# A change to a kernel

A Trainium2 kernel in raw Bass. Each change is traced through the code before it is run; then its result is given, and at the end why.

## The kernel

This version passes the check below. Parts that the changes do not touch are left out, as marked.

~~~python
from contextlib import ExitStack
import concourse.bass as bass
from concourse import mybir
P = 128
N = 1250
D = 512
NT = 10
LAST = N - (NT - 1) * P
KD = D // P
HEADS, DH = 8, 64
PAIRS = HEADS // 2
BLOCKS = [(0, 418), (418, 416), (834, 416)]
BW = 418
HID = 1024
KH = HID // P
EDGES = 40000
CE = 125
CP = 80
CJ = 4
NC = CP * CJ
WD = 32
NW = NT * P // WD
WPG = P // WD
WCOL = NT * WD
RING = 16
SPARE = 2
OHW = P + WCOL
USUAL = [-(-EDGES * min(WD, N - w * WD) // (N * CE)) + 1 for w in range(NW)]
FIRST = [sum(USUAL[:w]) for w in range(NW + 1)]
EXP = 16
DFF = 256
KF = DFF // P
EW = KD * DFF + KF * D
MAXT = 2 * N // P + EXP + 3
EPS = 1e-5
# ... lines 36 to 41 stand in the diff
    X = mybir.AxisListType.X
    xs = nc.dram_tensor("slots", [MAXT * P, D], f32, kind="Internal").ap()
    with ExitStack() as ctx:
        def sb(name, shape, dt=f32):
# ... lines 46 to 123 stand in the diff
        mask16 = sb("mask16", [P, NT * EXP], bf16)
        win_idx = sb("win_idx", [CP, NW])
        chunk_idx = sb("chunk_idx", [CP, CJ])
        chunk_neg = sb("chunk_neg", [CP, CJ])
        first5 = sb("first5", [CP, CJ])
# ... lines 129 to 131 left out
        bounds = sb("bounds", [1, NW, 2], i32)
# ... lines 133 to 136 left out
        below = sb("below", [P, EXP, EXP])
        eps_c = sb("eps_c", [P, 1])
        eps1 = sb("eps1", [P, 1])
# ... lines 140 to 144 left out
        mv = sb("mv", [P, NT, 2])
        std = sb("std", [P, NT])
        rstd = sb("rstd", [P, NT])
        gate = sb("gate", [P, 2, NT])
        slot = sb("slot", [P, 2, NT], i32)
# ... lines 150 to 159 stand in the diff
        xpad_ready, zeros_ready, pool_chain, consts_ready = (
            sem(s) for s in ("xpad_ready", "zeros_ready", "pool_chain", "consts_ready"))
        base_ready = sem("base_ready")
        dve_chain, var_ready, std_ready, xn_ready = (sem(s) for s in ("dve_chain", "var_ready", "std_ready", "xn_ready"))
        xnt_ps, xnt_saved = sem("xnt_ps"), sem("xnt_saved")
        proj_ps, proj_saved = sem("proj_ps"), sem("proj_saved")
        edge_ready, edge_ps, edge_saved, min_ps = (sem(s) for s in ("edge_ready", "edge_ps", "edge_saved", "min_ps"))
        marks_ready, mins_ps, mincol_ready, bounds_ready = (
            sem(s) for s in ("marks_ready", "mins_ps", "mincol_ready", "bounds_ready"))
        onehots_ready, onehots_used = sem("onehots_ready"), sem("onehots_used")
# ... lines 170 to 176 stand in the diff
            sem(s) for s in ("var2_ready", "std2_ready", "x2n_ready", "x2nt_ps", "x2nt_saved", "logit_ps"))
        shifted_ready, exp_ready, mask_ready, rank_ps, route_ready = (
            sem(s) for s in ("shifted_ready", "exp_ready", "mask_ready", "rank_ps", "route_ready"))
        gates_ready, gt_ps, gt_saved, gb_ps, gb_added = (
            sem(s) for s in ("gates_ready", "gt_ps", "gt_saved", "gb_ps", "gb_added"))
        scattered, w_ready = sem("scattered"), sem("w_ready")
        xg_in = [sem(f"xg_in{i}") for i in range(2)]
        xgt_ps = [sem(f"xgt_ps{i}") for i in range(2)]
        xgt_saved = [sem(f"xgt_saved{i}") for i in range(2)]
        h_ps = [sem(f"h_ps{i}") for i in range(2)]
        hb_ready = [sem(f"hb_ready{i}") for i in range(2)]
        hg_ready = [sem(f"hg_ready{i}") for i in range(2)]
        hgt_ps = [sem(f"hgt_ps{i}") for i in range(2)]
        hgt_saved = [sem(f"hgt_saved{i}") for i in range(2)]
        y_ps = [sem(f"y_ps{i}") for i in range(2)]
        y_saved = [sem(f"y_saved{i}") for i in range(2)]
        y_stored = [sem(f"y_stored{i}") for i in range(2)]
        yg_in = [sem(f"yg_in{t}") for t in range(NT)]
# ... lines 195 to 216 stand in the diff
            xv = x[0:(NT - 1) * P, :].rearrange("(t p) d -> p t d", p=P)
            sp.dma_start(xr[:, 0:5, :], xv[:, 0:5, :]).then_inc(x_in[0], 16)
            sp.dma_start(xr[:, 5:9, :], xv[:, 5:9, :]).then_inc(x_in[1], 16)
            sp.wait_ge(xpad_ready, 1)
# ... lines 221 to 251 stand in the diff
            n = sp.value_load(npair[0:1, 0:1], min_val=1, max_val=(MAXT - 1) // 2)
            with sp.Fori(0, n) as j:
                for a in range(2):
                    sp.wait_ge(xgt_ps[a], j + 1)
                    sp.dma_start(xg[:, a, :], xs[bass.ds((2 * j + 2 + a) * P, P), :]).then_inc(xg_in[a], 16)
                for a in range(2):
                    sp.wait_ge(y_saved[a], j + 2)
                    sp.dma_start(xs[bass.ds((2 * j + a) * P, P), :], y_sb[:, a, :]).then_inc(y_stored[a], 16)
            for a in range(2):
                sp.wait_ge(xg_in[a], 16 * (n + 1))
            for t in range(NT):
                sp.wait_ge(res_ready, t + 1)
                sp.dma_start(out[t * P:t * P + rows(t), :], xr[0:rows(t), t, :]).then_inc(stored, 16)
            sp.wait_ge(stored, 16 * NT)
        @block.gpsimd
        def _(pool):
            count = [0]
            def link(ins):
                count[0] += 1
                ins.then_inc(pool_chain, 1)
                pool.wait_ge(pool_chain, count[0])
            link(pool.memset(xr[96:P, NT - 1, :], 0.0))
# ... lines 274 to 281 stand in the diff
            pool.dma_start(eps_c[:, :], geps.partition_broadcast(P)).then_inc(eps_in, 16)
            pool.dma_start(b2_sb[:, :], eb2).then_inc(b2_in, 16)
            link(pool.memset(ident[:, :], 0.0))
            link(pool.affine_select(out=ident[:, :], in_=ident[:, :], compare_op=ALU.not_equal, fill=1.0,
                                    base=0, pattern=[[-1, P]], channel_multiplier=1))
            pool.sem_inc(consts_ready, 1)
            link(pool.memset(zeros, 0.0))
            pool.sem_inc(zeros_ready, 1)
# ... lines 290 to 303 left out
            ramp(win_idx[:, :], [[1, NW]])
            ramp(chunk_idx[:, :], [[1, CJ]], 0, CJ)
            ramp(chunk_neg[:, :], [[-1, CJ]], 0, -CJ)
            ramp(einv[:, :], [[-1, EXP]], EXP)
            ramp(thr[:, :], [[P, NT]])
# ... lines 309 to 319 stand in the diff
            for t in range(NT):
                for k in range(2):
                    pool.indirect_dma_start(
                        out=xs, out_offset=bass.IndirectOffsetOnAxis(ap=slot[0:rows(t), k, t:t + 1], axis=0),
                        in_=x2n[0:rows(t), t, :], in_offset=None).then_inc(scattered, 16)
            for e in range(EXP):
                pool.wait_ge(ew_in[e], 16)
                pool.sem_inc(w_ready, 1)
            n = pool.value_load(npair[0:1, 0:1], min_val=1, max_val=(MAXT - 1) // 2)
            for a in range(2):
                pool.wait_ge(y_stored[a], 16 * n + 16)
                pool.sem_inc(rows_stored, 1)
# ... lines 332 to 339 left out
        def _(act):
            copy = ACT.Copy
            for half in range(2):
                act.wait_ge(var_ready, half + 1)
                act.activation(std[:, 5 * half:5 * half + 5], std[:, 5 * half:5 * half + 5],
                               ACT.Sqrt).then_inc(std_ready, 1)
            for t in range(NT):
                act.wait_ge(xnt_ps, t + 1)
# ... lines 348 to 396 stand in the diff
                for o, n in BLOCKS:
                    act.wait_ge(hid_ps, g + 1)
                    act.activation(h_t[:, m, o:o + n], bank[g % 4][:, 0:n], ACT.Relu,
                                   bias=b1[:, m:m + 1]).then_inc(hid_saved, 1)
                    g += 1
            for t in range(NT):
# ... lines 403 to 407 left out
                act.activation(x2n_t[:, t % 2, :, :], bank[6][:, :].rearrange("p (k n) -> p k n", k=KD),
                               copy).then_inc(x2nt_saved, 1)
            act.wait_ge(shifted_ready, 1)
            act.activation(prob[:, :, :], logits[:, :, :], ACT.Exp).then_inc(exp_ready, 1)
# ... lines 412 to 417 stand in the diff
                               copy).then_inc(xgt_saved[a], 1)
            n = act.value_load(npair[0:1, 0:1], min_val=1, max_val=(MAXT - 1) // 2)
            with act.Fori(0, n) as j:
                for a in range(2):
                    act.wait_ge(hb_ready[a], j + 2)
                    act.activation(hg[:, a, :], hb[:, a, :], ACT.Gelu).then_inc(hg_ready[a], 1)
                for a in range(2):
                    act.wait_ge(xgt_ps[a], j + 2)
                    act.activation(xg_t[:, a, :, :], bank[4 + a][:, :].rearrange("p (k n) -> p k n", k=KD),
                                   copy).then_inc(xgt_saved[a], 1)
        @block.vector
        def _(dve):
            count = [0]
            def link(ins):
                count[0] += 1
                ins.then_inc(dve_chain, 1)
                dve.wait_ge(dve_chain, count[0])
            for half in range(2):
                for t in range(5 * half, 5 * half + 5):
# ... lines 437 to 440 left out
                    if t == NT - 1:
                        dve.wait_ge(x_in[2], 16)
                        dve.wait_ge(xpad_ready, 1)
# ... lines 444 to 467 left out
            dve.scalar_tensor_tensor(out=val_f, in0=val_f, scalar=float(WD), in1=off_i,
                                     op0=ALU.mult, op1=ALU.add).then_inc(edge_ready, 1)
# ... lines 470 to 479 left out
            dve.tensor_reduce(marks2, marks.rearrange("p a w j -> p (a w) j"), X, ALU.min).then_inc(marks_ready, 1)
            dve.wait_ge(mins_ps, 1)
            dve.tensor_reduce(mincol[:, :], bank[AW][0:2 * NW, 0:CP], X, ALU.min).then_inc(mincol_ready, 1)
# ... lines 483 to 488 left out
            dve.tensor_scalar(bounds[:, :, 1], minrow[:, NW:2 * NW], 1.0, None, ALU.add).then_inc(bounds_ready, 1)
            dve.wait_ge(edge_ps, 1)
            dve.tensor_copy(low[:, 0:NC].rearrange("p (c j) -> p j c", j=CJ),
                            bank[AW][0:CE, 0:NC].rearrange("p (j c) -> p j c", j=CJ)).then_inc(edge_saved, 1)
            dve.wait_ge(edge_ps, 2)
            link(dve.tensor_copy(val[:, 0:NC].rearrange("p (c j) -> p j c", j=CJ),
                                 bank[NB][0:CE, 0:NC].rearrange("p (j c) -> p j c", j=CJ)))
# ... lines 496 to 543 stand in the diff
                    dve.wait_ge(base_ready, NT)
                dve.wait_ge(mix_ps, t + 1)
                link(dve.tensor_tensor(xr[0:r, t, :], xr[0:r, t, :], bank[4 + t % 2][0:r, :], ALU.add))
                dve.sem_inc(x2_ready, 1)
                link(dve.bn_stats(stats[:, t, :], xr[:, t, :]))
# ... lines 549 to 552 left out
                if t == 0:
                    dve.wait_ge(hid_ps, KH * 3)
                dve.tensor_scalar(x2n[:, t, :], xr[:, t, :], mv[:, t, 0:1], rstd[:, t:t + 1],
                                  ALU.subtract, ALU.mult).then_inc(x2n_ready, 1)
# ... lines 557 to 565 left out
            dve.tensor_tensor(logits, logits, over_e(red), ALU.subtract).then_inc(shifted_ready, 1)
# ... lines 567 to 582 left out
            dve.sem_inc(mask_ready, 1)
            dve.tensor_tensor(tmp, oh1, over_e(gate[:, 0, :]), ALU.mult)
            link(dve.tensor_tensor(gates, oh2, over_e(gate[:, 1, :]), ALU.mult))
            link(dve.tensor_tensor(gates, gates, tmp, ALU.add))
            dve.sem_inc(gates_ready, 1)
            dve.wait_ge(rank_ps, 1)
            link(dve.tensor_copy(total, bank[3][:, 0:EXP]))
# ... lines 590 to 597 stand in the diff
                                   over_t(total), ALU.add))
            for k, oh in ((0, oh1), (1, oh2)):
                link(dve.tensor_tensor(tmp, oh, rank, ALU.mult))
                s_k = (sums_red, red3)[k]
# ... lines 602 to 611 left out
            dve.sem_inc(route_ready, 1)
            for t in range(NT):
                r = rows(t)
                dve.wait_ge(gb_ps, t + 1)
                dve.tensor_tensor(xr[0:r, t, :], xr[0:r, t, :], bank[2 + t % 2][0:r, :], ALU.add).then_inc(gb_added, 1)
            dve.wait_ge(eb1_in, 16)
            for a in range(2):
                dve.sem_inc(hb_ready[a], 1)
                dve.sem_inc(hgt_saved[a], 1)
                dve.sem_inc(y_saved[a], 1)
                dve.sem_inc(y_stored[a], 16)
            n = dve.value_load(npair[0:1, 0:1], min_val=1, max_val=(MAXT - 1) // 2)
            with dve.Fori(0, n) as j:
# ... lines 625 to 634 left out
                for a in range(2):
                    dve.wait_ge(y_ps[a], j + 1)
                    dve.wait_ge(y_stored[a], 16 * j + 16)
                    dve.tensor_copy(y_sb[:, a, :], bank[6 + a][:, :]).then_inc(y_saved[a], 1)
            for t in range(NT):
# ... lines 640 to 643 left out
                dve.scalar_tensor_tensor(out=xr[0:r, t, :], in0=yg[0:r, 1, t, :], scalar=gate[0:r, 1, t:t + 1],
                                         in1=xr[0:r, t, :], op0=ALU.mult, op1=ALU.add).then_inc(res_ready, 1)
        @block.tensor
        def _(pe):
            pe.sem_inc(spare_used, SPARE)
            pe.wait_ge(consts_ready, 2)
            for t in range(NT):
                pe.wait_ge(xn_ready, t + 1)
                if t >= 2:
                    pe.wait_ge(xnt_saved, t - 1)
                for k in range(KD):
                    ins = pe.transpose(bank[6 + t % 2][:, k * P:(k + 1) * P], xn[:, t, k * P:(k + 1) * P], ident[:, :])
# ... lines 656 to 679 stand in the diff
            pe.transpose(bank[NB][0:1, 0:CP], mincol[:, :], ident[0:CP, 0:CP]).then_inc(min_ps, 1)
            pe.wait_ge(bounds_ready, 1)
            pe.wait_ge(edge_ready, 2)
            for a, (bk, t) in enumerate(((AW, lo_f), (NB, val_f))):
                for jj in range(CJ):
                    ins = pe.transpose(bank[bk][0:CE, jj * CP:(jj + 1) * CP], t[:, jj * CE:(jj + 1) * CE],
# ... lines 686 to 692 stand in the diff
                if w:
                    pe.wait_ge(window_saved, w)
                def count_pair(of, at_slot, start, stop):
                    return pe.matmul(bank[AW][:, 0:WCOL], of[:, bass.ds(at_slot, P)], of[:, bass.ds(at_slot + P, WCOL)],
                                     start=start, stop=stop, skip_group_check=True)
                for k in range(USUAL[w]):
                    i = FIRST[w] + k
                    if k == USUAL[w] - 1:
                        with pe.If(lo + USUAL[w] < hi):
                            with pe.Fori(lo + USUAL[w], hi):
                                j = pe.snap(pairs, min_val=0, max_val=NW * NC)
                                pe.wait_ge(spare_ready, j + 1)
                                count_pair(spare, (j & (SPARE - 1)) * OHW, False, False).then_inc(spare_used, 1)
                                pe.reg_add(pairs, pairs, 1)
                    pe.wait_ge(onehots_ready, i + 1)
                    last = count_pair(ring, (i % RING) * OHW, k == 0, k == USUAL[w] - 1)
                    last.then_inc(onehots_used, 1)
            def neighbours(g, part):
                if part == 0:
                    pe.wait_ge(window_saved, WPG * (g + 1))
                    if g:
                        pe.wait_ge(rst_ready, g)
                for t in PARTS[part]:
                    ins = pe.matmul(bank[NB][:, :], a_t[:, g % 2, t, :], xn[:, t, :], start=(t == 0), stop=(t == NT - 1))
                if part == 2:
                    ins.then_inc(neigh_ps, 1)
            def turn(g):
                pe.wait_ge(rst_ready, g + 1)
                if g:
                    pe.wait_ge(rstt_saved, g)
                for k in range(KD):
# ... lines 724 to 753 stand in the diff
            g = 0
            for m in range(KH):
                for o, n in BLOCKS:
                    if g >= 4:
# ... lines 758 to 780 left out
            def route(t):
                pe.wait_ge(x2nt_saved, t + 1)
                for k in range(KD):
                    ins = pe.matmul(bank[7][:, t * EXP:(t + 1) * EXP], x2n_t[:, t % 2, k, :], rw_sb[:, k, :],
# ... lines 785 to 791 stand in the diff
            for t in range(NT + 2):
                if t < NT:
                    mix(t)
                if 0 <= t - 1 < NT:
# ... lines 796 to 808 left out
            for t in range(NT):
                if t >= 2:
                    pe.wait_ge(gt_saved, t - 1)
                pe.transpose(bank[t % 2][0:EXP, 0:P], gates[:, t, :], ident[:, :]).then_inc(gt_ps, 1)
# ... lines 813 to 883 left out
~~~

## The check

Each version is built for the chip and then run in the instruction-level simulator with its race detector on. The run must end, and the outputs must be finite and agree with the reference within bounds. A version can fail by a data race, a semaphore race, a deadlock, NaN or inf, wrong values, a read of memory that it has not written, or a refusal by the build. The simulator fills memory that was never written with NaN and refuses most reads of bytes that still belong to an earlier tile.

## Change 1, to the kernel above

~~~diff
--- before.py
+++ after.py
@@ -36,6 +36,7 @@
 SCALE = DH ** -0.5
 FAR = 1000.0
 def layer(nc, x, src, dst, wqkv, wo, bo, gw1, gb1, gw2, gb2, geps, rw, rb, ew, eb1, eb2, out):
+    f32r = mybir.dt.float32r
     f32, f16, bf16, i32 = mybir.dt.float32, mybir.dt.float16, mybir.dt.bfloat16, mybir.dt.int32
     ALU = mybir.AluOpType
     ACT = mybir.ActivationFunctionType
@@ -46,78 +47,91 @@
             return ctx.enter_context(nc.sbuf_tensor(name, shape, dt))
         def sem(name):
             return ctx.enter_context(nc.semaphore(name))
-        ARENA = 46080
-        arena = sb("arena", [P, ARENA])
-        def at(a, shape, dt=None, parts=P):
+        SLAB = 198848
+        SLAB_AT = -(-nc.sbuf_base // 32) * 32
+        arena = sb("arena", [P, SLAB // 4])
+        def at(a, shape, parts=P):
             n = 1
             for s in shape:
                 n *= s
-            v = arena[0:parts, a:a + n]
+            v = arena[0:parts, a // 4:a // 4 + n]
             if len(shape) == 2:
                 v = v.rearrange("p (a b) -> p a b", b=shape[1])
             if len(shape) == 3:
                 v = v.rearrange("p (a b c) -> p a b c", b=shape[1], c=shape[2])
             return v
-        xn = at(0, [NT, D])
-        zeros = at(5120, [D])
-        a_t = at(5120, [2, NT, P])
-        probs = at(7680, [2, 2, BW])
-        bias_b2, bias_bo = at(7680, [D]), at(7680 + D, [D])
-        ring = arena[0:CE, 9352:9352 + RING * OHW // 2].bitcast(f16)
-        E0 = 9352
-        src_i, dst_i = (arena[0:CP, E0 + a * 500:E0 + (a + 1) * 500].bitcast(i32) for a in (0, 1))
-        hi_i, lo_i, win_i, off_i = (arena[0:CP, E0 + a * 500:E0 + (a + 1) * 500].bitcast(i32)
-                                    for a in (2, 3, 4, 5))
-        lo_f = arena[0:CP, E0 + 3000:E0 + 3500]
-        val_f = arena[0:CP, 6200:6700]
-        marks = at(5700, [2, NW, CJ], parts=CP)
-        marks2 = arena[0:CP, 6020:6020 + 2 * NW]
-        spare = arena[0:CE, 12936:12936 + SPARE * OHW // 2].bitcast(f16)
-        rst = at(13384, [D])
+        def split_tensor(name, a, shape):
+            return nc.alloc_sbuf_tensor_at(name, [P] + shape, f32r, offset=SLAB_AT + a, align_bytes=8)
+        A_T, RINGB, VALB = 0, 10240, 24576
+        XN, RSTT, SET0 = 27216, 47696, 68176
+        SETB = 3 * 4 * N + 120
+        TMPK = SET0 + SETB
+        SET1 = 88416
+        PROBS = SET1 + SETB
+        NPB = 3
+        RSTB = PROBS + NPB * 2 * 4 * BW
+        SPAREB = RSTB + 4 * D
+        QT, KT, VT = 117408, 137408, 157888
+        xn = at(XN, [NT, D])
+        zeros = at(A_T, [D])
+        a_t = at(A_T, [2, NT, P])
+        marks = at(A_T + 2400, [2, NW, CJ], parts=CP)
+        marks2 = at(A_T + 3700, [2 * NW], parts=CP)
+        val_f = at(A_T + 4400, [500], parts=CP)
+        ring = at(RINGB, [RING * OHW // 2], parts=CE).bitcast(f16)
+        src_i, dst_i, hi_i, lo_i, win_i, off_i = (
+            at(RINGB + 2000 * a, [500], parts=CP).bitcast(i32) for a in range(6))
+        lo_f = at(RINGB + 12000, [500], parts=CP)
         NCP = NC + max(USUAL)
-        val = arena[0:CE, 13896:13896 + NCP]
-        low = arena[0:CE, 14226:14226 + NCP]
-        xn_t = at(14848, [KD, NT * P])
-        rst_t = at(14848, [KD, NT * P])
-        w1 = at(19968, [KD, HID])
-        q_t = at(24576, [PAIRS, N])
-        k_t = at(29696, [PAIRS, NT * P])
-        v = at(34816, [NT, D])
-        h_t = at(29696, [KH, N])
-        w_qkv = at(39936, [KD, 3 * D])
-        w2 = at(39936, [KH, D])
-        w_o = at(44032, [KD, D])
-        E_BASE = 4096
-        b1_all = arena[:, 0:EXP * DFF]
-        R0 = E_BASE + 4 * EW
+        val = at(VALB, [NCP], parts=CE)
+        low = at(VALB + 4 * NCP, [NCP], parts=CE)
+        xn_t = at(RSTT, [KD, NT * P])
+        rst_t = at(RSTT, [KD, NT * P])
+        k_hl = [split_tensor(f"k_hl{i}", b, [N]) for i, b in enumerate((SET0, SET1))]
+        q_hi = [split_tensor(f"q_hi{i}", b + 4 * N, [N]) for i, b in enumerate((SET0, SET1))]
+        q_lo = [split_tensor(f"q_lo{i}", b + 8 * N, [N]) for i, b in enumerate((SET0, SET1))]
+        k_lo = split_tensor("k_lo", TMPK, [N])
+        p_hi = split_tensor("p_hi", PROBS, [NPB, BW])
+        p_lo = split_tensor("p_lo", PROBS + NPB * 4 * BW, [NPB, BW])
+        rst = at(RSTB, [D])
+        spare = at(SPAREB, [SPARE * OHW // 2], parts=CE).bitcast(f16)
+        q_t = at(QT, [PAIRS, N])
+        k_t = at(KT, [PAIRS, NT * P])
+        v_hl = split_tensor("v_hl", VT, [NT, HEADS, 2, DH])
+        w_qkv = at(SET1, [KD, 3 * D])
+        w1 = at(SET0, [KD, HID])
+        w2 = at(SET1, [KH, D])
+        w_o = at(SET1 + KH * D * 4, [KD, D])
+        h_t = at(KT, [KH, N])
+        xr = at(VT + NT * D * 4, [NT, D])
+        E_BASE = 16384 // 4
+        b1_all = at(0, [EXP * DFF])
+        x2n = at(57344, [NT, D])
+        x2n_t = at(77824, [2, KD, P])
+        R0 = 81920
         def small(k, *shape):
-            return at(R0 + 160 * k, list(shape))
+            return at(R0 + 640 * k, list(shape))
         logits, prob, tmp, oh1, oh2, rank, gates = (small(k, NT, EXP) for k in range(7))
-        total = at(R0 + 1120, [EXP])
-        many = at(R0 + 1140, [EXP, NT])
-        ntile = at(R0 + 1300, [EXP])
-        tstart = at(R0 + 1316, [EXP])
-        tend = at(R0 + 1332, [EXP])
-        cum = at(R0 + 1350, [EXP, EXP])
-        red = at(R0 + 1606, [NT])
-        red2 = at(R0 + 1616, [NT])
-        red3 = at(R0 + 1626, [NT])
-        sums_red = at(R0 + 1636, [NT])
-        tef = at(R0 + 1650, [MAXT])
-        tcmp = at(R0 + 160 * 0, [MAXT, EXP])
-        x2n = at(18432, [NT, D])
-        x2n_t = at(23552, [2, KD, P])
-        S = 36864
+        tcmp = at(R0, [MAXT, EXP])
+        total = at(R0 + 4480, [EXP])
+        ntile = at(R0 + 4544, [EXP])
+        tstart = at(R0 + 4608, [EXP])
+        tend = at(R0 + 4672, [EXP])
+        red, red2, red3, sums_red = (at(R0 + 4736 + 40 * k, [NT]) for k in range(4))
+        tef = at(R0 + 4896, [MAXT])
+        many = at(R0 + 5056, [EXP, NT])
+        S = 147456
         xg = at(S, [2, D])
-        xg_t = at(S + 1024, [2, KD, P])
-        hb = at(S + 2048, [2, DFF])
-        hg = at(S + 2560, [2, DFF])
-        hg_t = at(S + 3072, [2, KF, P])
-        y_sb = at(S + 3584, [2, D])
-        gates_t = arena[0:EXP, S + 4608:S + 4608 + NT * P]
+        xg_t = at(S + 4096, [2, KD, P])
+        hb = at(S + 8192, [2, DFF])
+        hg = at(S + 10240, [2, DFF])
+        hg_t = at(S + 12288, [2, KF, P])
+        y_sb = at(S + 14336, [2, D])
+        gates_t = at(S + 18432, [NT * P], parts=EXP)
         yg = at(0, [2, NT, D])
-        xr = sb("xr", [P, NT, D])
         ident = sb("ident", [P, P])
+        cum = sb("cum", [P, EXP, EXP])
+        bias_b2, bias_bo = sb("bias_b2", [P, D]), sb("bias_bo", [P, D])
         iota16 = sb("iota16", [P, WCOL], f16)
         tri = sb("tri", [P, P], bf16)
         ones = sb("ones", [P, P], bf16)
@@ -150,10 +164,11 @@
         te = sb("te", [P, MAXT], i32)
         npair = sb("npair", [P, 1], i32)
         bank = [ctx.enter_context(nc.psum_tensor(f"bank{i}", [P, 512], f32)) for i in range(8)]
-        AV, AW, NB, TR = 4, 5, 6, 7
+        NQB, AV, AW, NB, TR = 3, 3, 5, 6, 7
         x_in = [sem(f"x_in{i}") for i in range(3)]
         edges_in, bias_in, b1_in, rw_in, rb_in, b2_in, eps_in = (
             sem(s) for s in ("edges_in", "bias_in", "b1_in", "rw_in", "rb_in", "b2_in", "eps_in"))
+        x_again = sem("x_again")
         wqkv_in, w1_in, w2_in, wo_in, eb1_in = (sem(s) for s in ("wqkv_in", "w1_in", "w2_in", "wo_in", "eb1_in"))
         ew_in = [sem(f"ew_in{e}") for e in range(EXP)]
         zero_filled = sem("zero_filled")
@@ -170,7 +185,11 @@
         spare_ready, spare_used = sem("spare_ready"), sem("spare_used")
         window_saved = sem("window_saved")
         neigh_ps, rst_ready, rstt_ps, rstt_saved = (sem(s) for s in ("neigh_ps", "rst_ready", "rstt_ps", "rstt_saved"))
-        qk_ps, probs_ready, av_step, av_saved = (sem(s) for s in ("qk_ps", "probs_ready", "av_step", "av_saved"))
+        qk_ps, p_hi_ready, p_lo_ready, av_step, av_half, av_saved = (
+            sem(s) for s in ("qk_ps", "p_hi_ready", "p_lo_ready", "av_step", "av_half", "av_saved"))
+        v_hi_ready, v_lo_ready = sem("v_hi_ready"), sem("v_lo_ready")
+        head_split = sem("head_split")
+        head_ready = [sem(f"head_ready{h}") for h in range(HEADS)]
         hid_ps, hid_saved = sem("hid_ps"), sem("hid_saved")
         mix_ps, x2_ready = sem("mix_ps"), sem("x2_ready")
         var2_ready, std2_ready, x2n_ready, x2nt_ps, x2nt_saved, logit_ps = (
@@ -195,22 +214,29 @@
         rows_stored, res_ready, stored = sem("rows_stored"), sem("res_ready"), sem("stored")
         def rows(t):
             return LAST if t == NT - 1 else P
-        steps = [(p, b, t) for p in range(PAIRS) for b in range(len(BLOCKS)) for t in range(NT)]
+        projections = [(which, p, b) for p in range(PAIRS) for which in ("k", "q") for b in range(len(BLOCKS))]
+        NPROJ = len(projections)
+        steps = [(h, b, t) for h in range(HEADS) for b in range(len(BLOCKS)) for t in range(NT)]
         NS = len(steps)
-        between = [[] for _ in range(NS)]
+        SPH = len(BLOCKS) * NT
+        EVERY = 5.6
+        pe_after, act_after, dve_after = ([[] for _ in range(NS + 12)] for _ in range(3))
         for w in range(NW):
-            s = 1 + (w * 11) // 4
-            between[s].append(("window", w))
+            done = int(w * EVERY) + 6
+            for k in range(USUAL[w]):
+                dve_after[int(w * EVERY + k * EVERY / USUAL[w])].append(("pair", w, k))
+            dve_after[done].append(("spare", w))
+            pe_after[done].append(("window", w))
+            act_after[done + 2].append(("window", w))
             if w % WPG == WPG - 1:
                 g = w // WPG
                 for part in range(3):
-                    between[min(s + part, NS - 1)].append(("sum", g, part))
-                between[min(s + 4, NS - 1)].append(("turn", g))
+                    pe_after[done + 2 + part].append(("sum", g, part))
+                dve_after[done + 5].append(("sum", g))
+                pe_after[done + 6].append(("turn", g))
+                act_after[done + 8].append(("turn", g))
         PARTS = [range(0, 4), range(4, 7), range(7, 10)]
-        def register_loop(eng, name, first):
-            r = eng.alloc_register(name)
-            eng.reg_mov(r, first)
-            return r
+        assert max(s for s in range(NS + 12) if pe_after[s]) < NS - 2
         block = ctx.enter_context(nc.Block())
         @block.sync
         def _(sp):
@@ -221,31 +247,38 @@
             sp.dma_start(xr[0:LAST, NT - 1, :], x[(NT - 1) * P:N, :]).then_inc(x_in[2], 16)
             for k in range(KD):
                 sp.dma_start(w_qkv[:, k, :], wqkv[:, k, :]).then_inc(wqkv_in, 16)
-            sp.dma_start(w1[:, :, :], gw1).then_inc(w1_in, 16)
             sp.wait_ge(zeros_ready, 1)
             sp.dma_start(xs.rearrange("(t p) d -> p t d", p=P),
                          zeros.unsqueeze(1).to_broadcast([P, MAXT, D])).then_inc(zero_filled, 16)
-            sp.wait_ge(proj_ps, 2 * KD * 3 + NT)
-            sp.dma_start(w2[:, :, :], gw2).then_inc(w2_in, 16)
-            sp.dma_start(w_o[:, :, :], wo).then_inc(wo_in, 16)
+            for h in range(HEADS):
+                own, other = slice(DH * (h % 2), DH * (h % 2) + DH), slice(DH - DH * (h % 2), 2 * DH - DH * (h % 2))
+                sp.wait_ge(head_split, h + 1)
+                for to, of in ((k_hl[h % 2], k_lo), (q_hi[h % 2], q_hi[h % 2]), (q_lo[h % 2], q_lo[h % 2])):
+                    sp.dma_start(to[other, :].bitcast(f32), of[own, :].bitcast(f32)).then_inc(head_ready[h], 16)
+            sp.wait_ge(qk_ps, SPH * (HEADS - 1))
+            sp.wait_ge(head_ready[HEADS - 1], 48)
+            sp.dma_start(w1[:, :, :], gw1).then_inc(w1_in, 16)
             def expert(e):
                 sp.dma_start(arena[:, E_BASE + e * EW:E_BASE + (e + 1) * EW], ew[e]).then_inc(ew_in[e], 16)
             sp.wait_ge(rstt_ps, NT)
             sp.wait_ge(av_step, NS)
+            sp.dma_start(xr[:, 0:9, :], xv).then_inc(x_again, 16)
+            sp.wait_ge(xpad_ready, 2)
+            sp.dma_start(xr[0:LAST, NT - 1, :], x[(NT - 1) * P:N, :]).then_inc(x_again, 16)
+            sp.dma_start(w2[:, :, :], gw2).then_inc(w2_in, 16)
+            sp.dma_start(w_o[:, :, :], wo).then_inc(wo_in, 16)
+            sp.dma_start(b1_all, eb1.partition_broadcast(P)).then_inc(eb1_in, 16)
+            expert(0)
             sp.wait_ge(base_ready, NT)
-            sp.dma_start(b1_all, eb1.partition_broadcast(P)).then_inc(eb1_in, 16)
-            for e in range(4):
+            for e in (1, 2):
                 expert(e)
             sp.wait_ge(hid_ps, KH * 3)
-            for e in (5, 6):
+            for e in (3, 4):
                 expert(e)
             sp.wait_ge(mix_ps, NT)
-            for e in range(10, EXP):
+            for e in range(9, EXP):
                 expert(e)
             sp.wait_ge(scattered, 16 * 2 * NT)
-            sp.wait_ge(gt_ps, NT)
-            for e in (4, 7, 8, 9):
-                expert(e)
             sp.wait_ge(zero_filled, 16)
             for a in range(2):
                 sp.dma_start(xg[:, a, :], xs[a * P:(a + 1) * P, :]).then_inc(xg_in[a], 16)
@@ -274,8 +307,8 @@
             pool.sem_inc(xpad_ready, 1)
             pool.dma_start(dst_i, dst.rearrange("(p n) -> p n", p=CP)).then_inc(edges_in, 16)
             pool.dma_start(src_i, src.rearrange("(p n) -> p n", p=CP)).then_inc(edges_in, 16)
-            pool.dma_start(bias_b2, gb2.partition_broadcast(P)).then_inc(bias_in, 16)
-            pool.dma_start(bias_bo, bo.partition_broadcast(P)).then_inc(bias_in, 16)
+            pool.dma_start(bias_b2[:, :], gb2.partition_broadcast(P)).then_inc(bias_in, 16)
+            pool.dma_start(bias_bo[:, :], bo.partition_broadcast(P)).then_inc(bias_in, 16)
             pool.dma_start(b1[:, :], gb1).then_inc(b1_in, 16)
             pool.dma_start(rw_sb[:, :, :], rw).then_inc(rw_in, 16)
             pool.dma_start(rb_sb[:, :], rb.partition_broadcast(P)).then_inc(rb_in, 16)
@@ -309,11 +342,28 @@
             ramp(tidx[:, :], [[1, MAXT]])
             pool.sem_inc(consts_ready, 1)
             pool.wait_ge(bias_in, 32)
-            link(pool.tensor_tensor(bias_b2, bias_b2, bias_bo, ALU.add))
-            for t in range(NT):
-                pool.wait_ge(xn_ready, t + 1)
+            link(pool.tensor_tensor(bias_b2[:, :], bias_b2[:, :], bias_bo[:, :], ALU.add))
+            for h in range(HEADS):
+                p, own, i = h // 2, slice(DH * (h % 2), DH * (h % 2) + DH), h % 2
+                pool.wait_ge(proj_saved, 6 * (p + 1))
+                if h >= 1:
+                    pool.wait_ge(head_ready[h - 1], 48)
+                if h >= 2:
+                    pool.wait_ge(qk_ps, SPH * (h - 1))
+                if h == 1:
+                    pool.wait_ge(proj_ps, NPROJ + NT)
+                link(pool.tensor_copy(k_hl[i][own, :], k_t[own, p, 0:N]))
+                link(pool.tensor_tensor(k_lo[own, :], k_t[own, p, 0:N], k_hl[i][own, :].bitcast(f32), ALU.subtract))
+                link(pool.tensor_copy(q_hi[i][own, :], q_t[own, p, :]))
+                link(pool.tensor_tensor(q_lo[i][own, :], q_t[own, p, :], q_hi[i][own, :].bitcast(f32), ALU.subtract))
+                pool.sem_inc(head_split, 1)
+            pool.wait_ge(av_step, NS)
+            link(pool.memset(xr[96:P, NT - 1, :], 0.0))
+            pool.sem_inc(xpad_ready, 1)
+            pool.wait_ge(x_again, 32)
+            for t in range(NT):
                 link(pool.tensor_tensor(xr[:, t, :], xr[:, t, :], xn[:, t, :], ALU.add))
-                link(pool.tensor_tensor(xr[:, t, :], xr[:, t, :], bias_b2, ALU.add))
+                link(pool.tensor_tensor(xr[:, t, :], xr[:, t, :], bias_b2[:, :], ALU.add))
                 pool.sem_inc(base_ready, 1)
             pool.wait_ge(route_ready, 1)
             pool.wait_ge(zero_filled, 16)
@@ -348,49 +398,50 @@
                 act.activation(xn_t[:, :, t * P:(t + 1) * P],
                                bank[6 + t % 2][:, :].rearrange("p (k n) -> p k n", k=KD),
                                copy).then_inc(xnt_saved, 1)
-            g = 0
-            for m in range(2 * KD):
-                for o, n in BLOCKS:
-                    act.wait_ge(proj_ps, g + 1)
-                    dst_t = q_t if m < KD else k_t
-                    act.activation(dst_t[:, m % KD, o:o + n], bank[g % 6][:, 0:n], copy).then_inc(proj_saved, 1)
-                    g += 1
-            for t in range(NT):
+            for g, (which, p, b) in enumerate(projections):
+                o, n = BLOCKS[b]
                 act.wait_ge(proj_ps, g + 1)
-                act.activation(v[:, t, :], bank[g % 6][:, :], copy).then_inc(proj_saved, 1)
-                g += 1
-            def save_attention(p, b):
+                if which == "k":
+                    act.activation(k_t[:, p, o:o + n], bank[g % 5][:, 0:n], copy).then_inc(proj_saved, 1)
+                else:
+                    act.activation(q_t[:, p, o:o + n], bank[g % 5][:, 0:n], copy, scale=SCALE).then_inc(proj_saved, 1)
+            for t in range(NT):
+                act.wait_ge(proj_ps, NPROJ + t + 1)
+                act.activation(v_hl[:, t, :, 0, :], bank[(NPROJ + t) % 5][:, :].rearrange("p (h d) -> p h d", h=HEADS),
+                               copy).then_inc(v_hi_ready, 1)
+            def save_attention(m):
+                h, b = m // 3, m % 3
                 o, n = BLOCKS[b]
-                act.wait_ge(av_step, NT * (p * 3 + b + 1))
-                act.activation(q_t[:, p, o:o + n], bank[AV][:, 0:n], copy).then_inc(av_saved, 1)
-            act.wait_ge(base_ready, NT)
-            turned = 0
-            for s, (p, b, t) in enumerate(steps):
+                act.wait_ge(av_step, NT * (m + 1))
+                act.activation(q_t[DH * (h % 2):DH * (h % 2) + DH, h // 2, o:o + n], bank[AV + m % 2][0:DH, 0:n],
+                               copy).then_inc(av_half, 1)
+            for s, (h, b, t) in enumerate(steps):
                 n = BLOCKS[b][1]
                 kt = rows(t)
                 act.wait_ge(qk_ps, s + 1)
-                if s >= 2:
-                    act.wait_ge(av_step, s - 1)
-                for h in range(2):
-                    ins = act.activation(probs[0:kt, s % 2, h, 0:n], bank[2 * (s % 2) + h][0:kt, 0:n],
-                                         ACT.Relu, scale=SCALE)
-                ins.then_inc(probs_ready, 1)
-                if s and s % NT == 0:
-                    save_attention(*steps[s - 1][0:2])
-                if s:
-                    for what in between[s - 1]:
-                        if what[0] == "turn":
-                            turned += 1
-                            act.wait_ge(rstt_ps, turned)
-                            act.activation(rst_t[:, :, (turned - 1) * P:turned * P],
-                                           bank[TR][:, :].rearrange("p (k n) -> p k n", k=KD),
-                                           copy).then_inc(rstt_saved, 1)
-            save_attention(PAIRS - 1, 2)
-            while turned < NT:
-                turned += 1
-                act.wait_ge(rstt_ps, turned)
-                act.activation(rst_t[:, :, (turned - 1) * P:turned * P],
-                               bank[TR][:, :].rearrange("p (k n) -> p k n", k=KD), copy).then_inc(rstt_saved, 1)
+                if s >= NPB:
+                    act.wait_ge(av_step, s - NPB + 1)
+                if s == 0:
+                    act.wait_ge(proj_ps, NPROJ + NT)
+                act.activation(p_hi[0:kt, s % NPB, 0:n], bank[s % NQB][0:kt, 0:n], ACT.Relu).then_inc(p_hi_ready, 1)
+                if s > NT and s % NT == 1:
+                    save_attention(s // NT - 1)
+                for what, i in act_after[s]:
+                    if what == "window":
+                        act.wait_ge(onehots_used, FIRST[i + 1])
+                        g = i // WPG
+                        if i % WPG == 0 and g >= 2:
+                            act.wait_ge(neigh_ps, g - 1)
+                        if i == 0:
+                            act.wait_ge(zero_filled, 16)
+                        act.activation(a_t[:, g % 2, :, (i % WPG) * WD:(i % WPG + 1) * WD],
+                                       bank[AW][:, 0:WCOL].rearrange("p (b d) -> p b d", b=NT),
+                                       copy).then_inc(window_saved, 1)
+                    else:
+                        act.wait_ge(rstt_ps, i + 1)
+                        act.activation(rst_t[:, :, i * P:(i + 1) * P],
+                                       bank[TR][:, :].rearrange("p (k n) -> p k n", k=KD), copy).then_inc(rstt_saved, 1)
+            save_attention(HEADS * 3 - 1)
             act.wait_ge(b1_in, 16)
             g = 0
             for m in range(KH):
@@ -412,6 +463,9 @@
             for t in range(NT):
                 act.wait_ge(gt_ps, t + 1)
                 act.activation(gates_t[:, t * P:(t + 1) * P], bank[t % 2][0:EXP, 0:P], copy).then_inc(gt_saved, 1)
+            act.wait_ge(scattered, 16 * 2 * NT)
+            for e in range(5, 9):
+                act.dma_start(arena[:, E_BASE + e * EW:E_BASE + (e + 1) * EW], ew[e]).then_inc(ew_in[e], 16)
             for a in range(2):
                 act.wait_ge(xgt_ps[a], 1)
                 act.activation(xg_t[:, a, :, :], bank[4 + a][:, :].rearrange("p (k n) -> p k n", k=KD),
@@ -496,48 +550,64 @@
             dve.sem_inc(edge_saved, 1)
             dve.wait_ge(eps_in, 16)
             link(dve.tensor_scalar_add(eps1[:, :], eps_c[:, :], 1.0))
-            dve.wait_ge(bounds_ready, 1)
-            dve.wait_ge(zero_filled, 16)
             dve.memset(val[:, NC:NCP], -1e6)
             link(dve.memset(low[:, NC:NCP], 0.0))
-            pairs = register_loop(dve, "dve_pairs", 0)
+            dve.wait_ge(bounds_ready, 1)
+            for t in range(NT):
+                dve.wait_ge(v_hi_ready, t + 1)
+                dve.tensor_tensor(v_hl[:, t, :, 1, :], bank[(NPROJ + t) % 5][:, :].rearrange("p (h d) -> p h d", h=HEADS),
+                                  v_hl[:, t, :, 0, :].bitcast(f32), ALU.subtract).then_inc(v_lo_ready, 1)
+            pairs = dve.alloc_register("dve_pairs")
+            dve.reg_mov(pairs, 0)
+            chunks = {}
             def onehots(to, at_slot, c, ready):
                 dve.tensor_scalar(to[:, bass.ds(at_slot, P)], iota16[0:CE, 0:P],
                                   low[:, bass.ds(c, 1)], None, ALU.is_equal)
                 dve.tensor_scalar(to[:, bass.ds(at_slot + P, WCOL)], iota16[0:CE, :],
                                   val[:, bass.ds(c, 1)], None, ALU.is_equal).then_inc(ready, 1)
-            def sums(g):
-                dve.wait_ge(neigh_ps, g + 1)
-                if g >= 1:
-                    dve.wait_ge(rstt_ps, g)
-                dve.scalar_tensor_tensor(out=rst, in0=xn[:, g, :], scalar=eps1[:, 0:1], in1=bank[NB][:, :],
-                                         op0=ALU.mult, op1=ALU.add).then_inc(rst_ready, 1)
-            for w in range(NW):
-                if w:
-                    link(dve.tensor_scalar(val, val, float(-WCOL), None, ALU.add))
-                lo = dve.value_load(bounds[0:1, w, 0:1], min_val=0, max_val=NC - 1)
-                hi = dve.value_load(bounds[0:1, w, 1:2], min_val=1, max_val=NC)
-                for k in range(USUAL[w]):
-                    i = FIRST[w] + k
-                    if i >= RING:
-                        dve.wait_ge(onehots_used, i - RING + 1)
-                    onehots(ring, (i % RING) * OHW, lo + k, onehots_ready)
-                with dve.If(lo + USUAL[w] < hi):
-                    with dve.Fori(lo + USUAL[w], hi) as c:
-                        i = dve.snap(pairs, min_val=0, max_val=NW * NC)
-                        dve.wait_ge(spare_used, i + 1)
-                        onehots(spare, (i & (SPARE - 1)) * OHW, c, spare_ready)
-                        dve.reg_add(pairs, pairs, 1)
-                g = w // WPG
-                dve.wait_ge(onehots_used, FIRST[w + 1])
-                if w % WPG == 0 and g >= 2:
-                    dve.wait_ge(neigh_ps, g - 1)
-                o = (w % WPG) * WD
-                dve.tensor_copy(a_t[:, g % 2, :, o:o + WD],
-                                bank[AW][:, 0:WCOL].rearrange("p (b d) -> p b d", b=NT)).then_inc(window_saved, 1)
-                if w % WPG == 0 and g >= 1:
-                    sums(g - 1)
-            sums(NT - 1)
+            def do(what, i, k=0):
+                if what == "pair":
+                    if k == 0:
+                        if i:
+                            link(dve.tensor_scalar(val, val, float(-WCOL), None, ALU.add))
+                        chunks[i] = dve.value_load(bounds[0:1, i, 0:1], min_val=0, max_val=NC - 1)
+                    q = FIRST[i] + k
+                    if q >= RING:
+                        dve.wait_ge(onehots_used, q - RING + 1)
+                    onehots(ring, (q % RING) * OHW, chunks[i] + k, onehots_ready)
+                elif what == "spare":
+                    lo = chunks[i]
+                    hi = dve.value_load(bounds[0:1, i, 1:2], min_val=1, max_val=NC)
+                    with dve.If(lo + USUAL[i] < hi):
+                        with dve.Fori(lo + USUAL[i], hi) as c:
+                            q = dve.snap(pairs, min_val=0, max_val=NW * NC)
+                            dve.wait_ge(spare_used, q + 1)
+                            onehots(spare, (q & (SPARE - 1)) * OHW, c, spare_ready)
+                            dve.reg_add(pairs, pairs, 1)
+                else:
+                    dve.wait_ge(neigh_ps, i + 1)
+                    if i >= 1:
+                        dve.wait_ge(rstt_ps, i)
+                    dve.scalar_tensor_tensor(out=rst, in0=xn[:, i, :], scalar=eps1[:, 0:1], in1=bank[NB][:, :],
+                                             op0=ALU.mult, op1=ALU.add).then_inc(rst_ready, 1)
+            def add_attention(m):
+                h, b = m // 3, m % 3
+                o, n = BLOCKS[b]
+                to = q_t[DH * (h % 2):DH * (h % 2) + DH, h // 2, o:o + n]
+                dve.wait_ge(av_half, m + 1)
+                dve.tensor_tensor(to, to, bank[AV + m % 2][DH:P, 0:n], ALU.add).then_inc(av_saved, 1)
+            for s, (h, b, t) in enumerate(steps):
+                n = BLOCKS[b][1]
+                kt = rows(t)
+                dve.wait_ge(p_hi_ready, s + 1)
+                dve.scalar_tensor_tensor(out=p_lo[0:kt, s % NPB, 0:n], in0=bank[s % NQB][0:kt, 0:n], scalar=0.0,
+                                         in1=p_hi[0:kt, s % NPB, 0:n].bitcast(f32), op0=ALU.max,
+                                         op1=ALU.subtract).then_inc(p_lo_ready, 1)
+                if s > NT and s % NT == 2:
+                    add_attention(s // NT - 1)
+                for what in dve_after[s]:
+                    do(*what)
+            add_attention(HEADS * 3 - 1)
             for t in range(NT):
                 r = rows(t)
                 if t == 0:
@@ -590,8 +660,8 @@
             link(dve.tensor_tensor(many, total.unsqueeze(2).to_broadcast([P, EXP, NT]),
                                    thr[:, :].unsqueeze(1).to_broadcast([P, EXP, NT]), ALU.is_gt))
             link(dve.tensor_reduce(ntile, many, X, ALU.add))
-            link(dve.tensor_tensor(cum, ntile.unsqueeze(1).to_broadcast([P, EXP, EXP]), below[:, :, :], ALU.mult))
-            link(dve.tensor_reduce(tstart, cum, X, ALU.add))
+            link(dve.tensor_tensor(cum[:, :, :], ntile.unsqueeze(1).to_broadcast([P, EXP, EXP]), below[:, :, :], ALU.mult))
+            link(dve.tensor_reduce(tstart, cum[:, :, :], X, ALU.add))
             dve.tensor_tensor(tend, tstart, ntile, ALU.add)
             link(dve.tensor_scalar(total, tstart, float(P), None, ALU.mult))
             link(dve.tensor_tensor(rank, bank[2][:, 0:NT * EXP].rearrange("p (t e) -> p t e", e=EXP),
@@ -656,24 +726,16 @@
                 ins.then_inc(xnt_ps, 1)
             pe.wait_ge(xnt_saved, NT)
             pe.wait_ge(wqkv_in, 16 * KD)
-            g = 0
-            for m in range(2 * KD):
-                for o, n in BLOCKS:
-                    if g >= 6:
-                        pe.wait_ge(proj_saved, g - 5)
-                    for k in range(KD):
-                        ins = pe.matmul(bank[g % 6][:, 0:n], w_qkv[:, k, m * P:(m + 1) * P], xn_t[:, k, o:o + n],
-                                        start=(k == 0), stop=(k == KD - 1))
-                    ins.then_inc(proj_ps, 1)
-                    g += 1
-            for t in range(NT):
-                pe.wait_ge(proj_saved, g - 5)
+            for g, (which, p, b) in enumerate(projections):
+                o, n = BLOCKS[b]
+                c = (D if which == "k" else 0) + p * P
+                if g >= 5:
+                    pe.wait_ge(proj_saved, g - 4)
                 for k in range(KD):
-                    ins = pe.matmul(bank[g % 6][:, :], xn_t[:, k, t * P:(t + 1) * P], w_qkv[:, k, 2 * D:3 * D],
+                    ins = pe.matmul(bank[g % 5][:, 0:n], w_qkv[:, k, c:c + P], xn_t[:, k, o:o + n],
                                     start=(k == 0), stop=(k == KD - 1))
                 ins.then_inc(proj_ps, 1)
-                g += 1
-            pe.wait_ge(proj_saved, g)
+            pe.wait_ge(proj_saved, NPROJ)
             pe.wait_ge(marks_ready, 1)
             pe.transpose(bank[AW][0:2 * NW, 0:CP], marks2, ident[0:CP, 0:CP]).then_inc(mins_ps, 1)
             pe.wait_ge(mincol_ready, 1)
@@ -686,7 +748,16 @@
                                        ident[0:CP, 0:CP])
                 ins.then_inc(edge_ps, 1)
             pe.wait_ge(edge_saved, 2)
-            pairs = register_loop(pe, "pe_pairs", 0)
+            for t in range(NT):
+                if t >= 5:
+                    pe.wait_ge(v_lo_ready, t - 4)
+                for k in range(KD):
+                    ins = pe.matmul(bank[(NPROJ + t) % 5][:, :], xn_t[:, k, t * P:(t + 1) * P], w_qkv[:, k, 2 * D:3 * D],
+                                    start=(k == 0), stop=(k == KD - 1))
+                ins.then_inc(proj_ps, 1)
+            pe.wait_ge(v_lo_ready, NT)
+            pairs = pe.alloc_register("pe_pairs")
+            pe.reg_mov(pairs, 0)
             def window(w):
                 lo = pe.value_load(bounds[0:1, w, 0:1], min_val=0, max_val=NC - 1)
                 hi = pe.value_load(bounds[0:1, w, 1:2], min_val=1, max_val=NC)
@@ -724,30 +795,35 @@
                     ins = pe.transpose(bank[TR][:, k * P:(k + 1) * P], rst[:, k * P:(k + 1) * P], ident[:, :])
                 ins.then_inc(rstt_ps, 1)
             def scores(s):
-                p, b, t = steps[s]
+                h, b, t = steps[s]
                 o, n = BLOCKS[b]
                 kt = rows(t)
-                if s >= 2:
-                    pe.wait_ge(probs_ready, s - 1)
-                for h in range(2):
-                    ins = pe.matmul(bank[2 * (s % 2) + h][0:kt, 0:n], k_t[DH * h:DH * h + DH, p, t * P:t * P + kt],
-                                    q_t[DH * h:DH * h + DH, p, o:o + n], start=True, stop=True)
+                if s >= NQB:
+                    pe.wait_ge(p_lo_ready, s - NQB + 1)
+                if s % SPH == 0:
+                    pe.wait_ge(head_split, h + 1)
+                    pe.wait_ge(head_ready[h], 48)
+                for first, q in ((True, q_hi), (False, q_lo)):
+                    ins = pe.matmul(bank[s % NQB][0:kt, 0:n], k_hl[h % 2][:, t * P:t * P + kt], q[h % 2][:, o:o + n],
+                                    start=first, stop=not first)
                 ins.then_inc(qk_ps, 1)
             scores(0)
-            for s, (p, b, t) in enumerate(steps):
-                if s + 1 < NS:
-                    scores(s + 1)
+            scores(1)
+            for s, (h, b, t) in enumerate(steps):
+                if s + 2 < NS:
+                    scores(s + 2)
                 n = BLOCKS[b][1]
                 kt = rows(t)
-                pe.wait_ge(probs_ready, s + 1)
-                if t == 0 and s:
-                    pe.wait_ge(av_saved, s // NT)
-                for h in range(2):
-                    c = (2 * p + h) * DH
-                    ins = pe.matmul(bank[AV][DH * h:DH * h + DH, 0:n], v[0:kt, t, c:c + DH], probs[0:kt, s % 2, h, 0:n],
-                                    start=(t == 0), stop=(t == NT - 1))
-                ins.then_inc(av_step, 1)
-                for what in between[s]:
+                m = s // NT
+                if t == 0 and m >= 2:
+                    pe.wait_ge(av_saved, m - 1)
+                pe.wait_ge(p_hi_ready, s + 1)
+                pe.matmul(bank[AV + m % 2][:, 0:n], v_hl[0:kt, t, h, :, :], p_hi[0:kt, s % NPB, 0:n],
+                          start=(t == 0), stop=False)
+                pe.wait_ge(p_lo_ready, s + 1)
+                pe.matmul(bank[AV + m % 2][:, 0:n], v_hl[0:kt, t, h, :, :], p_lo[0:kt, s % NPB, 0:n],
+                          start=False, stop=(t == NT - 1)).then_inc(av_step, 1)
+                for what in pe_after[s]:
                     {"window": window, "sum": neighbours, "turn": turn}[what[0]](*what[1:])
             pe.wait_ge(rstt_saved, NT)
             pe.wait_ge(w1_in, 16)
@@ -785,7 +861,7 @@
                                     start=(k == 0), stop=(k == KD - 1))
                 ins.then_inc(logit_ps, 1)
             pe.wait_ge(hid_saved, g)
-            pe.wait_ge(av_saved, PAIRS * 3)
+            pe.wait_ge(av_saved, HEADS * 3)
             pe.wait_ge(w2_in, 16)
             pe.wait_ge(wo_in, 16)
             pe.wait_ge(rw_in, 16)
~~~

### Trace

1. The diff in order.
- The arena becomes a 198848-byte slab with byte offsets. f32r tensors are laid over it; xr moves into it; cum and the two biases leave it.
- Banks: scores 0-2, AV 3-4, AW 5, NB 6, TR 7.
- Semaphores: x_again, p_hi_ready, p_lo_ready, av_half, v_hi_ready, v_lo_ready, head_split, head_ready[8].
- Steps run per head (240). Window, pair, spare, sum and turn work is listed per engine.
- SP carries the half copies, reloads x and reorders experts. Pool splits k and q and adds the base later.
- ACT makes p_hi and saves a_t and rst_t; DVE makes p_lo and the one-hots; PE multiplies split operands.

2. Slab layout in bytes.
- a_t 0-10240, ring 10240-24576.
- val and low use 8*NCP. USUAL[0] = ceil(8.192)+1 = 10, so NCP = 330 and they end at 27216 = XN.
- xn ends at 47696, xn_t at 68176 = SET0. SETB = 15120, so TMPK is 83296-88296, below SET1 = 88416.
- PROBS = 103536, plus 10032 gives RSTB 113568; spare 115616-117408 = QT. k_t 137408-157888, v_hl to 198848.
- The f32r offsets are multiples of 8.
- Growth: the old arena plus xr was 204800; the slab plus cum (1024) and two biases (4096) is 203968. Space shrinks.

3. Is w_qkv (88416-112992) overwritten early? It covers SET1 and the probabilities.
- Pool at h = 1 has `pool.wait_ge(proj_ps, NPROJ + NT)`; ACT has the same wait at s = 0. DVE's p_lo follows p_hi_ready.
- Head 0 and k_lo stay below 88416; rst starts above 112992. Safe.

4. Projection banks. Projection g uses bank g%5 and waits for proj_saved g-4.
- Value tile t uses (24+t)%5, starting at bank 4. ACT reads it, then DVE after v_hi_ready t+1.
- PE waits v_lo_ready t-4 from t = 5: tile 5 reuses tile 0's bank once v_lo_ready is 1. The edge transposes use banks 5 and 6.
- DVE reaches v_lo after saving the edges, which PE awaits before the value matmuls. No cycle.

5. Head splitting. For h = 0, own is 0:64: Pool writes k_hl, k_lo, q_hi, q_lo there, links each one, then raises head_split.
- SP copies k_lo into the other half of k_hl and duplicates q_hi and q_lo, 3*16 = 48. PE awaits head_split h+1 and head_ready[h] 48, so all 128 rows are written.
- The contraction gives (k_hi+k_lo) times q_hi, then q_lo. The scale is already in q.
- k_lo reuse waits head_ready[h-1]. At h = 2 the set reuse waits qk_ps 30; at h = 7, qk_ps 180 and head_ready[6].
- Pool touches SBUF only.

6. Scores and probabilities. scores(3) reuses bank 0 and waits p_lo_ready 1, raised after DVE's read, which itself follows ACT's. ACT and DVE never share a bank unordered.
- Slot s%3 waits av_step s-2, which ends step s-3. Rows 0:kt (98 at t = 9) are written before they are read.
- `p_lo = max(score,0) - p_hi` has one PSUM and one SBUF input. The Trainium skill allows at most one PSUM tensor input for VectorE.

7. Value products. The stationary is [kt, 2*64], so hi sums land in rows 0:64 and lo sums in 64:128.
- start is on the first p_hi matmul only; one group is open per bank.
- ACT saves rows 0:64 at s = 11, DVE adds rows 64:128 after av_half 1 at s = 12, and PE at s = 20 waits av_saved 1.
- q_t rows of head h are overwritten only after the split has read them, as scores needed head_split.

8. Does hidden matmul g = 3 write bank 3 too early? m = 22 lies there. DVE adds it at s = 232, before p_lo(239) in a strict FIFO, and PE has awaited p_lo_ready 240. Bank 4 (m = 23) is awaited as av_saved 24 before mix.

9. Schedule for deadlock. Window 0: pairs finish at s = 5, PE counts at 6, ACT saves at 8. qk_ps 9 comes from scores(8), issued before that window.
- Pair q = 16 at s = 8 needs onehots_used 1, given by PE at 6.
- Group 0 (w = 3, done 22): sums at PE 24-26, window saved by ACT at 24, DVE sum at 27, turn at PE 28, ACT copy at 30. Each producer precedes its consumer.
- w = 39: done 224, turn 230, ACT 232, below 238.

10. a_t moved from DVE to ACT. The zeros in bytes 0-2048 are guarded by `act.wait_ge(zero_filled, 16)` at i = 0; slot reuse waits neigh_ps g-1. marks2 and val_f have been read by PE before onehots_used 10.

11. Spare order. spare w sits at int(5.6w)+6, pair (w+1,0) at int(5.6(w+1)). For w = 0 that is 6 against 5.
- So `val` is shifted by -WCOL before window 0's spare pairs are made. For w = 1 both are 11 and spare comes first; w = 2 gives 17 against 16, wrong again.
- Any spare chunk in such a window would count against the next window: wrong values.
- Does one occur? `lo + USUAL < hi` needs more than 10 chunks. With sorted, uniform targets a window holds about 1024 edges, deviation near 32; with an offset up to 124 it must hold more than 1126. That is over three deviations even at the worst offset. The inputs and bounds arithmetic are not printed, so the branch is probably not taken.

12. xr over v_hl tiles 5-9. The value saves follow all layer-norm reads through xn_ready and PE. The reload waits av_step 240. The pad memset precedes SP's tile 9 load through xpad_ready 2; Pool waits x_again 32.

13. Late reuse.
- w1 (68176-84560) waits qk_ps 210, so head 6 is done, and head_ready[7], so k_lo is read.
- w2 and w_o wait av_step 240. h_t ends at 177408, below xr 178368.
- Expert 0 (16384-24576) waits rstt_ps. Experts 1-2 wait base_ready. 3-4 (to 57344) wait hid_ps. 9-15 (90112-147456) wait mix_ps.
- Experts 5-8 (57344-90112) cover x2n, the routing tiles and gates: ACT has awaited gt_ps 10 and scattered. The part of the routing code that is left out is assumed to precede route_ready.
- gates_t ends at 171008, below xr.

14. Legality. f32r operands come from converting writes or copies of converted bytes through f32 views, so the DMAs do not cast. Widths 418, 416, 128 and 98 fit a bank. The Trainium skill does not say how a builder checks rounded operands.

15. Weighing. The one concrete fault is the spare order, which needs an overfull window that looks unlikely. The riskiest new access is the f32r set over w_qkv, closed by `pool.wait_ge(proj_ps, NPROJ + NT)`. A pass is expected, with wrong values from a taken spare branch as the main rival.

Verdict before the run: it passes the check (chance of passing: 70 in 100).

### Result

The version failed with a data race.

~~~text
RaceCondition: Single-core race (core 0)
WRITE(arena) without proper synchronization with prior op READ(arena) which is DVE instruction #95, but this WRITE is only synchronized with DVE instructions through #93.
Prior Instruction I-1926 : DVE TensorScalarPtr out=[dt.float16@arena_set+7040:[[99424, 125], [1, 320]]] in=[dt.float16@iota16_set:[[320, 125], [1, 320]], dt.float32@arena_set:R[DVE_tmp_1931][[49712, 125], [1, 1]]] op0=AluOpType.is_equal reverse0=False op1=AluOpType.bypass reverse1=False apply_transpose=False is_tensor_scalar_addr=False is_scalar_tensor_tensor=False is_tensor_tensor_scan=False negate_second_output=False  update:S[onehots_ready]++1
Current Instruction I-2009 : DVE TensorScalarPtr out=[dt.float32@arena_set+6144:[[49712, 125], [1, 330]]] in=[dt.float32@arena_set+6144:[[49712, 125], [1, 330]], -320] op0=AluOpType.add reverse0=False op1=AluOpType.bypass reverse1=False apply_transpose=False is_tensor_scalar_addr=False is_scalar_tensor_tensor=False is_tensor_tensor_scan=False negate_second_output=False  update:S[dve_chain]++1
~~~

## Trying a fix

I-2009 adds -320 to the 330 elements of `val` (element 6144, byte 24576). I-1926 writes ring slot 4 (half-word 7040), so DVE #95 is pair q = 4 at step 2, still reading `val`. At step 5, `p_hi_ready` 6 covers only p_lo of step 2, #93: scores(5) waits `p_lo_ready` 3. The old code waited `onehots_used` FIRST[w+1] before each shift; the change moved that wait to ACT with the a_t copy, leaving `link(dve.tensor_scalar(val, ...))` unguarded. The repair must order all reads of the previous window before the shift, spare ones included. PE's `onehots_used` does both; `onehots_ready` would miss spares. Step 11's order slip is mended too: `done` one step earlier puts spare w after its last pair and before shift w+1.

~~~diff
--- before.py
+++ after.py
@@ -223,5 +223,5 @@
         pe_after, act_after, dve_after = ([[] for _ in range(NS + 12)] for _ in range(3))
         for w in range(NW):
-            done = int(w * EVERY) + 6
+            done = int(w * EVERY) + 5
             for k in range(USUAL[w]):
                 dve_after[int(w * EVERY + k * EVERY / USUAL[w])].append(("pair", w, k))
@@ -570,4 +570,5 @@
                     if k == 0:
                         if i:
+                            dve.wait_ge(onehots_used, FIRST[i])
                             link(dve.tensor_scalar(val, val, float(-WCOL), None, ALU.add))
                         chunks[i] = dve.value_load(bounds[0:1, i, 0:1], min_val=0, max_val=NC - 1)
~~~

PE counts a window's last pair after its spares, so FIRST[i] orders every earlier read of `val`. The risk is deadlock. PE window i-1 sits at int(5.6(i-1))+5, never later than the shift's step int(5.6i), and DVE has made that step's p_lo. Last pairs fall no later than `done`; sums and turns keep their distances to it. No space is added. A fault hidden behind this early race, or a numerical miss, remains the main doubt. Chance of passing: 77 in 100.

The patched version passed the check.

The run confirms that both hunks together end the race and pass; the patched version was not run on a chip, and no run tested the `done` hunk alone. The patch cures the fault as the passing kernel did. It gives up run-ahead: DVE shifts and makes window i's pairs only once PE has counted window i-1, although completion of DVE's own reads would do. The `done` hunk is more than a mend of the spare order, because the new wait needs it. With `done` at int(5.6w) + 6, DVE would wait at step 5 for `onehots_used` 10. PE would raise that count only in window 0 after step 6, and step 6 on PE waits for `p_lo_ready` 7, which DVE makes after the shift. By the printed code that is a deadlock; no run tested the wait alone.

## Why change 1 failed

The deciding rule comes from the message: earlier issue on DVE does not order a read before a later write of the same bytes, and `link` waits after its write, not before it. `dve.wait_ge(onehots_used, FIRST[w + 1])` protected these lines before the change. The Trainium skill measures a same-engine read-after-write as unsafe; this is a write after a read, so chip harm is unclear (not run).

The trace in hindsight. Step 11 was at the exact line: "So `val` is shifted by -WCOL before window 0's spare pairs are made." It asked which value a later reader would see and never whether earlier readers had finished. Step 10 noted "a_t moved from DVE to ACT" but not that `dve.wait_ge(onehots_used, FIRST[w + 1])` left DVE's stream with it. What remained, `dve.wait_ge(onehots_used, q - RING + 1)`, does not run before q = 16, while the first shift comes at q = 10. Both facts are printed.

Step 6 closed `p_lo` correctly but did not use its count to ask how far back DVE's work was known to be complete.

Step 11's second fault, spare pairs made after the shift, is real in order, though no run shows that the branch is taken. The patched version does not have it: spare w sits at int(5.6w) + 5, and where pair (w+1, 0) falls on the same step it is appended later. Step 15's "The one concrete fault is the spare order" was therefore false: the shift with no wait before it was a second one, and the one that the run reported.

To carry over. When a wait moves from one engine to another with its copy, list every buffer on the first engine that the wait also protected, including one that engine both reads and later rewrites in place. Trace whether the remaining semaphores reach past the last reader.
